# A change to a kernel

A Trainium2 kernel in Tile for eight cores. Each change is traced through the code before it is run; then its result is given, and at the end why.

## The inputs

From the reference program:

~~~python
kernel_name = 'mk_hybrid_d1_jaxref_r8_485be2'
~~~

The reference program's inputs, by name, type and shape, before any split over the cores:

~~~text
L0_attn_a_x: bfloat16 [16, 256, 128]
L0_attn_a_w_qkv: bfloat16 [128, 384]
L0_attn_a_w_out: bfloat16 [128, 128]
L0_attn_a_head_scales: bfloat16 [8]
L0_attn_b_Wq: bfloat16 [128, 128]
L0_attn_b_Wk: bfloat16 [128, 128]
L0_attn_b_Wv: bfloat16 [128, 128]
L0_ffn_Wr: bfloat16 [8, 128]
L0_ffn_br: bfloat16 [8]
L0_ffn_W1: bfloat16 [8, 512, 128]
L0_ffn_b1: bfloat16 [8, 512]
L0_ffn_W2: bfloat16 [8, 128, 512]
L0_ffn_b2: bfloat16 [8, 128]
L0_ffn_gamma: bfloat16 [128]
L0_ffn_beta: bfloat16 [128]
~~~

## The kernel

This version passes the check below.

~~~python
import concourse.bass as bass
from concourse import mybir
F32 = mybir.dt.float32
BF = mybir.dt.bfloat16
U32 = mybir.dt.uint32
ALU = mybir.AluOpType
ACT = mybir.ActivationFunctionType
AX = mybir.AxisListType
P = 128
LEAD = 4.0
NT = 4
PIN = True
def input_shard_spec():
    return {"L0_attn_a_x": (("core_a", "core_b", "hbm"), None, None)}
class Buf:
    def __init__(self, make=None, bank=False, ap=None):
        self.make, self.bank, self.ap = make, bank, ap
        self.slot = None
        self.writers, self.readers = [], []
        self.left = 0
    def __getitem__(self, k):
        return self.ap[k]
class Node:
    __slots__ = ("cost", "fn", "deps", "outs", "w", "r", "cp", "bias", "n", "end", "eng", "cols", "wait")
LAT = {"T": 0.17, "A": 0.22, "D": 0.13, "P": 0.18, "S": 1.0}
class Plan:
    def __init__(self, banks):
        self.nodes, self.banks, self.bias = [], banks, 0.0
        self.direct = None
    def op(self, cost, fn, r=(), w=(), acc=False):
        n = Node()
        n.cost, n.fn, n.w, n.r = cost, fn, w, r
        if self.direct is not None:
            self.direct(n)
            return
        n.deps, n.outs, n.bias, n.n = set(), [], self.bias, len(self.nodes)
        for t in r:
            n.deps.update(t.writers)
        for t in w:
            if acc and t.writers:
                n.deps.add(t.writers[0])
            else:
                n.deps.update(t.writers)
                n.deps.update(t.readers)
        for t in r:
            t.readers.append(n)
        for t in w:
            t.writers.append(n)
        for t in {id(t): t for t in (*r, *w)}.values():
            t.left += 1
        n.deps.discard(n)
        self.nodes.append(n)
    def order(self):
        for n in self.nodes:
            for d in n.deps:
                d.outs.append(n)
            n.wait = len(n.deps)
        for n in reversed(self.nodes):
            own = min(c / 1950.0 if e == "T" else c for e, c in n.cost.items())
            lat = max(LAT[e] for e in n.cost)
            n.cp = own + max([lat + o.cp for o in n.outs], default=0.0)
        free = {e: 0.0 for e in "TADPS"}
        ready = {e: [] for e in "TADPS"}
        avail = {}
        ticks = {}
        used = [None] * self.banks
        out = []
        def push(n):
            avail[n] = max([d.end + (LAT[d.eng] if d.eng != e0 else min(LAT[d.eng], 0.13 if d.eng != "T" else 0.0))
                            for d in n.deps for e0 in (next(iter(n.cost)),)], default=0.0)
            for e in n.cost:
                ready[e].append(n)
        for n in self.nodes:
            if n.wait == 0:
                push(n)
        now, left, running = 0.0, len(self.nodes), []
        while left:
            progress = False
            for e in "TADPS":
                if free[e] > now + 1e-9:
                    continue
                best = None
                for n in ready[e]:
                    if avail[n] > now + 1e-9:
                        continue
                    need = sum(1 for t in n.w if t.bank and t.slot is None)
                    if need and need + (2 if any(t.bank and t.slot is None and t.long for t in n.w) else 0) > used.count(None):
                        continue
                    if best is None or n.cp + n.bias > best.cp + best.bias:
                        best = n
                if best is None:
                    continue
                n = best
                for x in n.cost:
                    ready[x].remove(n)
                for t in n.w:
                    if t.bank and t.slot is None:
                        t.slot = used.index(None)
                        used[t.slot] = t
                c = n.cost[e]
                if e == "T":
                    k = int(now / 3.41)
                    f = 1950.0 if ticks.get(k - 1, 0) >= 3060 else 1200.0
                    ticks[k] = ticks.get(k, 0) + c
                    c = c / f
                n.eng, n.end = e, now + c
                free[e] = n.end
                out.append((now, len(out), n))
                running.append(n)
                left -= 1
                progress = True
            if progress:
                continue
            nxt = min([free[e] for e in "TADPS" if free[e] > now + 1e-9] +
                      [avail[n] for e in "TADPS" for n in ready[e] if avail[n] > now + 1e-9] +
                      [n.end for n in running], default=None)
            now = max(now, nxt)
            for n in [n for n in running if n.end <= now + 1e-9]:
                running.remove(n)
                for o in n.outs:
                    o.wait -= 1
                    if o.wait == 0:
                        push(o)
                for t in {id(t): t for t in (*n.r, *n.w)}.values():
                    t.left -= 1
                    if t.left == 0 and t.bank and t.slot is not None:
                        used[t.slot] = None
        self.span = max(n.end for n in self.nodes)
        return out
def kernel(tc, ins, outs):
    nc = tc.nc
    out = outs[0]
    x_d = ins["L0_attn_a_x"]
    NB = 2
    nc.scalar.preload_act_table_set("natural_log_exp_and_others")
    with (
        tc.sbuf_pool(name="const", bufs=1) as cp,
        tc.sbuf_pool(name="work", bufs=1) as wp,
        tc.psum_pool(name="ps", bufs=1) as ps,
    ):
        plan = Plan(8)
        op = plan.op
        serial = [0]
        engines = {"T": nc.tensor, "A": nc.scalar, "D": nc.vector, "P": nc.gpsimd, "S": nc.sync}
        def sb(shape, dt, name):
            t = Buf(ap=cp.tile(shape, dt, name=name))
            t.name = name
            return t
        def rot(shape, dt, tag, bufs):
            return Buf(make=lambda: wp.tile(shape, dt, name=tag, tag=tag, bufs=bufs))
        def bank(shape, dt, long=False):
            t = Buf(bank=True)
            t.long = long
            t.make = lambda: ps.tile(shape, dt, name="bank", tag=f"bank{t.slot}")
            return t
        def emit(n):
            for t in n.w:
                if t.ap is None:
                    t.ap = t.make()
            if PIN:
                seen = len(nc.cur_bb.bb.instructions)
            n.fn(n.eng)
            if PIN:
                pin(n.eng, seen)
        last = {}
        def pin(e, seen):
            for i in nc.cur_bb.bb.instructions[seen:]:
                if e != "S" and e in last and last[e].engine == i.engine:
                    tc.add_manual_dep(i, last[e].name,
                                      mybir.DependencyInfo(mybir.DependencyClass.NoSync, mybir.DependencyReason.DATA),
                                      reason="order")
                last[e] = i
        def pe(cols, fn, r, w, acc=False):
            op({"T": cols}, lambda e: fn(), r, w, acc)
        def dve(us, fn, r, w):
            op({"D": us}, lambda e: fn(nc.vector), r, w)
        def act(us, fn, r, w):
            op({"A": us}, lambda e: fn(nc.scalar), r, w)
        def pool(us, fn, r, w):
            op({"P": us}, lambda e: fn(nc.gpsimd), r, w)
        def dma(us, fn, r, w):
            op({"S": us}, lambda e: fn(nc.sync), r, w)
        def copy(dst, src, n, r, w, half=False):
            def go(e):
                if e == "A":
                    nc.scalar.copy(out=dst(), in_=src())
                else:
                    nc.vector.tensor_copy(out=dst(), in_=src())
            op({"A": n / 1200.0 + 0.052, "D": n / (1920.0 if half else 960.0) + 0.065}, go, r, w)
        x_bf = [sb([P, 2, P], BF, f"x_bf{b}") for b in range(NB)]
        for b in range(NB):
            nc.sync.dma_start(out=x_bf[b][:], in_=x_d[b].rearrange("(t p) d -> p t d", p=P))
        hs = sb([P, 8], BF, "hs")
        wqkv = sb([P, 384], BF, "wqkv")
        nc.scalar.dma_start(out=wqkv[:], in_=ins["L0_attn_a_w_qkv"][:, :])
        nc.scalar.dma_start(out=hs[:], in_=ins["L0_attn_a_head_scales"][:].partition_broadcast(P))
        ident = sb([P, P], BF, "ident")
        shift = sb([P, P], BF, "shift")
        nc.gpsimd.memset(ident[:], 0.0)
        nc.gpsimd.affine_select(out=ident[:], in_=ident[:], compare_op=ALU.not_equal, fill=1.0,
                                base=0, pattern=[[-1, P]], channel_multiplier=1)
        nc.gpsimd.affine_select(out=shift[:], in_=ident[:], compare_op=ALU.not_equal, fill=-1.0,
                                base=-127, pattern=[[0, P]], channel_multiplier=1)
        w1r = [sb([P, 4, 512], BF, f"w1r{h}") for h in range(2)]
        w1full = cp.tile([P, 8, 512], BF, name="w1T")
        w1T = [Buf(ap=w1full[:, e, :]) for e in range(8)]
        w2T = [sb([P, 4, 4, P], BF, f"w2T{h}") for h in range(2)]
        wr_n = sb([8, P], BF, "wr_n")
        br_n = sb([8, 1], BF, "br_n")
        b2_n = sb([8, P], BF, "b2_n")
        nc.gpsimd.dma_start(out=wr_n[:], in_=ins["L0_ffn_Wr"][:, :])
        nc.gpsimd.dma_start(out=br_n[:], in_=ins["L0_ffn_br"][:].unsqueeze(1))
        nc.gpsimd.dma_start(out=w1full[127:128, :, :], in_=ins["L0_ffn_b1"][:, :].unsqueeze(0))
        for h in range(2):
            e4 = slice(4 * h, 4 * h + 4)
            nc.sync.dma_start_transpose(out=w1r[h][:].rearrange("p e f -> p (e f)"),
                                        in_=ins["L0_ffn_W1"][e4].rearrange("e f d -> (e f) d"))
        wout = sb([P, P], BF, "wout")
        nc.scalar.dma_start(out=wout[:], in_=ins["L0_attn_a_w_out"][:, :])
        x_pr = sb([P, NB, 2, P], BF, "x_pr")
        nc.scalar.dma_start(out=x_pr[:], in_=x_d.rearrange("b (p t) d -> p b t d", t=2))
        wb_n = sb([P, 3, P], BF, "wb_n")
        for h in range(2):
            e4 = slice(4 * h, 4 * h + 4)
            nc.sync.dma_start_transpose(out=w2T[h][:].rearrange("p c e d -> p c (e d)"),
                                        in_=ins["L0_ffn_W2"][e4].rearrange("e d f -> (e d) f"))
        nc.gpsimd.dma_start(out=b2_n[:], in_=ins["L0_ffn_b2"][:, :])
        gam = sb([P, P], BF, "gam")
        bet = sb([P, P], BF, "bet")
        nc.sync.dma_start(out=bet[:], in_=ins["L0_ffn_beta"][:].partition_broadcast(P))
        for i, k in enumerate(("Wq", "Wk", "Wv")):
            nc.sync.dma_start(out=wb_n[:, i, :], in_=ins["L0_attn_b_" + k][:, :])
        nc.sync.dma_start(out=gam[:], in_=ins["L0_ffn_gamma"][:].partition_broadcast(P))
        for t, us in [(x_bf[0], 2.6), (x_bf[1], 0.7), (hs, 0.1), (wqkv, 0.4), (wr_n, 0.1), (br_n, 0.0), (wout, 0.2),
                      (x_pr, 0.4), (w1r[0], 1.8), (w1r[1], 1.8), (w2T[0], 1.8), (w2T[1], 1.8)] + \
                [(b2_n, 0.1), (bet, 0.2), (wb_n, 0.9), (gam, 0.3)]:
            op({"S": us}, lambda e: None, (), (t,))
        cmask = sb([P, P], BF, "cmask")
        eps = sb([P, 1], F32, "eps")
        dirs = sb([P, 8, 3], F32, "dirs")
        nc.vector.memset(eps[:], 1e-5)
        s3 = 1.0 / (3.0 ** 0.5)
        for j in range(3):
            dv = dirs[:].rearrange("p (a m z) j -> p a m z j", m=2, z=1 << (2 - j))
            for m in range(2):
                nc.vector.memset(dv[:, :, m, :, j], (2 * m - 1) * s3)
        nc.gpsimd.memset(cmask[:], 0.0)
        nc.gpsimd.affine_select(out=cmask[:], in_=cmask[:], compare_op=ALU.is_ge, fill=-1e30,
                                base=0, pattern=[[1, P]], channel_multiplier=-1)
        va = [sb([P, 2, 8, 17], BF, f"va_{b}") for b in range(NB)]
        vb = [sb([P, 2, 16, 9], BF, f"vb_{b}") for b in range(NB)]
        ya = [[sb([P, 2, P], BF, f"ya_{b}_{l}") for l in range(2)] for b in range(NB)]
        wrep = [[sb([P, 2, 4, 32], BF, f"wrep_{b}_{l}") for l in range(2)] for b in range(NB)]
        wqa = sb([P, 2, 4, 2, 16], BF, "wqa")
        wqb = sb([P, 4, 4, 4, 8], BF, "wqb")
        nc.vector.memset(wqa[:], 0.0)
        for b in range(NB):
            nc.gpsimd.memset(va[b][:, :, :, 16:17], 1.0)
            nc.gpsimd.memset(ya[b][0][:, :, 127:128], 1.0)
        iota8 = sb([P, 2, 8], F32, "iota8")
        for e in range(8):
            nc.gpsimd.memset(iota8[:, :, e:e + 1], float(e))
        for b in range(NB):
            nc.gpsimd.memset(wrep[b][0][:], 0.0)
        nc.gpsimd.memset(wqb[:], 0.0)
        for b in range(NB):
            nc.gpsimd.memset(vb[b][:, :, :, 8:9], 1.0)
            nc.gpsimd.memset(ya[b][1][:, :, 127:128], 1.0)
            nc.gpsimd.memset(wrep[b][1][:], 0.0)
        op({"P": 3.0}, lambda e: None, (), (ident, cmask, shift))
        x1 = [sb([P, 2, P], F32, f"x1_{b}") for b in range(NB)]
        x2 = [sb([P, 2, P], F32, f"x2_{b}") for b in range(NB)]
        x3 = [sb([P, 2, P], F32, f"x3_{b}") for b in range(NB)]
        xo = [sb([P, 2, P], BF, f"xo_{b}") for b in range(NB)]
        ind = sb([P, 32], BF, "ind")
        wbT = sb([P, 3, P], BF, "wbT")
        wrT = sb([P, 2, 8], BF, "wrT")
        def prep_wqa():
            wq_v = wqkv[:, 0:128].rearrange("p (h d) -> p h d", d=16)
            pr = sb([P, 8, 3], F32, "pr")
            prs = sb([P, 8], F32, "prs")
            wq4 = wqkv[:, 0:128].rearrange("p (i v d) -> p i v d", v=2, d=16)
            pr4 = pr[:].rearrange("p (i v) d -> p i v d", v=2)
            dve(0.1, lambda v: v.tensor_tensor(out=pr[:], in0=wq_v[:, :, 0:3], in1=dirs[:], op=ALU.mult),
                (wqkv,), (pr,))
            dve(0.1, lambda v: v.tensor_reduce(out=prs[:], in_=pr[:], axis=AX.X, op=ALU.add), (pr,), (prs,))
            dve(0.1, lambda v: v.scalar_tensor_tensor(out=prs[:], in0=prs[:], scalar=4.0, in1=hs[:], op0=ALU.mult,
                                                      op1=ALU.mult), (prs, hs), (prs,))
            dve(0.1, lambda v: v.tensor_tensor(out=pr[:], in0=dirs[:], in1=prs[:].unsqueeze(2).to_broadcast([P, 8, 3]),
                                               op=ALU.mult), (prs,), (pr,))
            for v in range(2):
                pool(0.17, lambda g, v=v: g.tensor_copy(out=wqa[:, v, :, v, 3:16], in_=wq4[:, :, v, 3:16]),
                     (wqkv,), (wqa,))
            for v in range(2):
                dve(0.08, lambda d, v=v: d.tensor_tensor(out=wqa[:, v, :, v, 0:3], in0=wq4[:, :, v, 0:3],
                                                         in1=pr4[:, :, v, :], op=ALU.add), (wqkv, pr), (wqa,))
        def prep_router():
            wr_a = sb([8, P], F32, "wr_a")
            wr127 = sb([8, 1], F32, "wr127")
            wr_hl = sb([8, 2, P], BF, "wr_hl")
            pool(0.1, lambda v: v.tensor_copy(out=wr127[:], in_=wr_n[:, 127:128]), (wr_n,), (wr127,))
            pool(0.3, lambda v: v.tensor_scalar(out=wr_a[:], in0=wr_n[:], scalar1=wr127[:], scalar2=None,
                                                op0=ALU.subtract), (wr_n, wr127), (wr_a,))
            pool(0.1, lambda v: v.tensor_copy(out=wr_a[:, 127:128], in_=br_n[:]), (br_n,), (wr_a,))
            pool(0.2, lambda v: v.tensor_copy(out=wr_hl[:, 0, :], in_=wr_a[:]), (wr_a,), (wr_hl,))
            pool(0.3, lambda v: v.tensor_tensor(out=wr_hl[:, 1, :], in0=wr_a[:], in1=wr_hl[:, 0, :], op=ALU.subtract),
                 (wr_a, wr_hl), (wr_hl,))
            dve(0.2, lambda v: v.tensor_reduce(out=ind[:], in_=ident[:].rearrange("p (j e) -> p e j", j=4), axis=AX.X,
                                               op=ALU.max), (ident,), (ind,))
            pw = bank([P, 2, 8], BF)
            def go():
                for i in range(2):
                    nc.tensor.transpose(pw[:, i, :], wr_hl[:, i, :], ident[0:8, 0:8])
            pe(128, go, (wr_hl, ident), (pw,))
            dve(0.08, lambda v: v.tensor_copy(out=wrT[:], in_=pw[:]), (pw,), (wrT,))
        def prep_w1():
            for e in range(8):
                pb = bank([P, 512], F32)
                pe(512, lambda e=e, pb=pb: nc.tensor.matmul(pb[:], lhsT=shift[:], rhs=w1r[e // 4][:, e % 4, :],
                                                            start=True, stop=True), (w1r[e // 4], shift), (pb,))
                copy(lambda e=e: w1T[e][0:127, :], lambda pb=pb: pb[0:127, :], 512, (pb,), (w1T[e],))
        def prep_wb():
            pb = bank([P, 3, P], BF)
            def go():
                for i in range(3):
                    nc.tensor.transpose(pb[:, i, :], wb_n[:, i, :], ident[:])
            pe(384, go, (wb_n, ident), (pb,))
            copy(lambda: wbT[:], lambda: pb[:], 384, (pb,), (wbT,), half=True)
            pq = wbT[:, 0, :].rearrange("p (i v d) -> p i v d", v=4, d=8)
            for v in range(4):
                pool(0.15, lambda g, v=v: g.tensor_copy(out=wqb[:, v, :, v, :], in_=pq[:, :, v, :]), (wbT,), (wqb,))
        def ln_stats(b, src, name):
            st = sb([P, 2, 6], F32, f"st{name}")
            mv = sb([P, 2, 2], F32, f"mv{name}")
            rs = sb([P, 2], F32, f"rs{name}")
            def s(v):
                for t in range(2):
                    v.bn_stats(out=st[:, t, :], in_=src[:, t, :])
                for t in range(2):
                    v.bn_aggr(out=mv[:, t, :], in_=st[:, t, :])
            dve(0.6, s, (src,), (st, mv))
            act(0.19, lambda a: a.activation(out=rs[:], in_=mv[:, :, 1], func=ACT.Ln, bias=eps[:]), (mv,), (rs,))
            act(0.1, lambda a: a.activation(out=rs[:], in_=rs[:], func=ACT.Exp, scale=-0.5), (rs,), (rs,))
            return mv, rs
        def ln_apply(eng, us, dst, src, mv, rs, n=P):
            def go(v):
                for t in range(2):
                    v.tensor_scalar(out=dst[:, t, 0:n], in0=src[:, t, 0:n], scalar1=mv[:, t, 0:1],
                                    scalar2=rs[:, t:t + 1], op0=ALU.subtract, op1=ALU.mult)
            eng(us, go, (src, mv, rs), (dst,))
        def transposed(src, ap, name):
            pt = bank([P, 2, P], BF)
            def go():
                for t in range(2):
                    nc.tensor.transpose(pt[:, t, :], ap(t), ident[:])
            pe(256, go, (src, ident), (pt,))
            dst = sb([P, 2 * P], BF, name)
            copy(lambda: dst[:], lambda: pt[:].rearrange("p t q -> p (t q)"), 256, (pt,), (dst,), half=True)
            return dst
        def attn(b, name, src, wqT, wq, nv, wkvT, wk, wv, V, hd, scale, causal):
            nh = 4 * nv
            mv, rs = ln_stats(b, src, name)
            y = sb([P, 2, P], BF, f"y{name}")
            ln_apply(dve, 0.46, y, src, mv, rs)
            yT = transposed(y, lambda t: y[:, t, :], f"yT{name}")
            kT = sb([P, 256], BF, f"kT{name}")
            qT = [sb([P, 2, 256], BF, f"qT{name}{g}") for g in range(nv // 2)]
            pk = bank([P, 256], F32)
            pe(256, lambda: nc.tensor.matmul(pk[:], lhsT=wk(), rhs=yT[:], start=True, stop=True), (yT, wkvT), (pk,))
            copy(lambda: kT[:], lambda: pk[:], 256, (pk,), (kT,))
            for g in range(nv // 2):
                pq = bank([P, 2, 256], F32)
                def go(pq=pq, g=g):
                    for v in range(2):
                        nc.tensor.matmul(pq[:, v, :], lhsT=wq(2 * g + v), rhs=yT[:], start=True, stop=True)
                pe(512, go, (yT, wqT), (pq,))
                copy(lambda g=g: qT[g][:], lambda pq=pq: pq[:], 512, (pq,), (qT[g],))
                if g == 0:
                    pv = bank([P, 2, P], F32)
                    def gov():
                        for t in range(2):
                            nc.tensor.matmul(pv[:, t, :], lhsT=yT[:, t * P:(t + 1) * P], rhs=wv(), start=True, stop=True)
                    pe(256, gov, (yT, wkvT), (pv,))
                    copy(lambda: V[:, :, :, 0:hd], lambda: pv[:].rearrange("p t (h d) -> p t h d", d=hd), 256, (pv,), (V,))
            po = bank([P, 2, nh, hd + 1], F32, True)
            first = [True]
            for g in range(nv // 2):
                for r in range(2):
                    for c in range(2):
                        qs = P if (causal and c == 1) else 0
                        nq = 256 - qs
                        Ss = [bank([P, 2, nq], F32) for _ in range(2)]
                        def go(Ss=Ss, g=g, r=r, c=c, qs=qs):
                            for rr in range(2 if causal else 0):
                                nc.tensor.matmul(Ss[rr][:, :, 0:P], lhsT=ident[:],
                                                 rhs=cmask[:].unsqueeze(1).to_broadcast([P, 2, P]), start=True, stop=True)
                            for v in range(2):
                                for rr in range(2):
                                    i = 2 * r + rr
                                    nc.tensor.matmul(Ss[rr][:, v, :], lhsT=kT[32 * i:32 * i + 32, c * P:(c + 1) * P],
                                                     rhs=qT[g][32 * i:32 * i + 32, v, qs:256],
                                                     start=not causal and v == 0, stop=True, skip_group_check=True)
                        pe(2 * nq + (512 if causal else 60), go, (kT, qT[g]) + ((cmask, ident) if causal else ()), Ss)
                        for rr in range(2):
                            pT = rot([P, 2, 256], BF, f"pT{b}", 16)
                            S = Ss[rr]
                            act(2 * nq / 1200.0 + 0.052,
                                lambda a, pT=pT, S=S, nq=nq: a.activation(out=pT[:, :, 0:nq], in_=S[:], func=ACT.Exp,
                                                                          scale=scale), (S,), (pT,))
                            def gop(pT=pT, rr=rr, g=g, r=r, c=c, qs=qs):
                                for v in range(2):
                                    h = nv * (2 * r + rr) + 2 * g + v
                                    for t in range(2):
                                        if causal and t < c:
                                            continue
                                        o0 = t * P - qs
                                        nc.tensor.matmul(po[:, t, h, :], lhsT=pT[:, v, o0:o0 + P], rhs=V[:, c, h, :],
                                                         start=first[0], stop=True, skip_group_check=True)
                                        first[0] = False
                            pe(70 if causal and c else 140, gop, (pT, V), (po,), acc=True)
            rl = sb([P, 2, nh], F32, f"rl{name}")
            dve(0.16, lambda v: v.reciprocal(out=rl[:], in_=po[:, :, :, hd]), (po,), (rl,))
            return po, rl
        def attn_a(b):
            po, rl = attn(b, f"a{b}", x_bf[b], wqa, lambda v: wqa[:, v].rearrange("p i v d -> p (i v d)"), 2,
                          wqkv, lambda: wqkv[:, 128:256], lambda: wqkv[:, 256:384], va[b], 16, 0.25, True)
            on = sb([P, 2, 8, 16], BF, f"on{b}")
            dve(0.34, lambda v: v.tensor_tensor(out=on[:], in0=po[:, :, :, 0:16],
                                                in1=rl[:].unsqueeze(3).to_broadcast([P, 2, 8, 16]), op=ALU.mult),
                (po, rl), (on,))
            oT = transposed(on, lambda t: on[:, t].rearrange("p h d -> p (h d)"), f"oT{b}")
            pr_ = bank([P, 2, P], F32)
            oTv = oT[:].rearrange("c (q t) -> c t q", t=2)
            def go():
                for t in range(2):
                    nc.tensor.matmul(pr_[:, t, :], lhsT=oTv[:, t, :], rhs=wout[:], start=True, stop=True)
            pe(256, go, (oT, wout), (pr_,))
            dve(0.34, lambda v: v.tensor_tensor(out=x1[b][:], in0=pr_[:], in1=x_pr[:, b], op=ALU.add), (pr_, x_pr),
                (x1[b],))
        def attn_b(b):
            po, rl = attn(b, f"b{b}", x2[b], wqb, lambda v: wqb[:, v].rearrange("p i v d -> p (i v d)"), 4,
                          wbT, lambda: wbT[:, 1, :], lambda: wbT[:, 2, :], vb[b], 8, 1.0 / (8.0 ** 0.5), False)
            on = sb([P, 2, 16, 8], F32, f"onb{b}")
            dve(0.34, lambda v: v.tensor_tensor(out=on[:], in0=po[:, :, :, 0:8],
                                                in1=rl[:].unsqueeze(3).to_broadcast([P, 2, 16, 8]), op=ALU.mult),
                (po, rl), (on,))
            dve(0.3, lambda v: v.tensor_tensor(out=x3[b][:], in0=on[:].rearrange("p t h d -> p t (h d)"), in1=x2[b][:],
                                               op=ALU.add), (on, x2[b]), (x3[b],))
        def experts(b, nm, which, ysrc, yap, oap, obank, fresh):
            first = [fresh]
            for e in which:
                for g in range(2):
                    ph = bank([P, 2, 256], F32)
                    def go1(ph=ph, e=e, g=g):
                        for c in range(2):
                            f0 = (2 * g + c) * P
                            nc.tensor.matmul(ph[:, c, :], lhsT=w1T[e][:, f0:f0 + P], rhs=yap(e), start=True, stop=True)
                    pe(512, go1, (ysrc(e), w1T[e]), (ph,))
                    hT = rot([P, 2, 256], BF, f"hT{b}", 16)
                    def relu(en, hT=hT, ph=ph):
                        if en == "A":
                            nc.scalar.activation(out=hT[:], in_=ph[:], func=ACT.Relu)
                        else:
                            nc.vector.tensor_scalar(out=hT[:], in0=ph[:], scalar1=0.0, scalar2=None, op0=ALU.max)
                    op({"A": 0.48, "D": 0.6}, relu, (ph,), (hT,))
                    def go2(hT=hT, e=e, g=g):
                        for c in range(2):
                            for t in range(2):
                                nc.tensor.matmul(oap(e, t), lhsT=hT[:, c, t * P:(t + 1) * P],
                                                 rhs=w2T[e // 4][:, 2 * g + c, e % 4, :],
                                                 start=first[0], stop=True, skip_group_check=True)
                                first[0] = False
                    pe(512, go2, (hT, w2T[e // 4]), (obank,), acc=True)
        def ffn(b, l, src, dst):
            nm = f"f{b}{l}"
            mv, rs = ln_stats(b, src, nm)
            yg = ya[b][l]
            ln_apply(dve, 0.46, yg, src, mv, rs, 127)
            yT = transposed(yg, lambda t: yg[:, t, :], f"yT{nm}")
            yf = sb([P, 2, P], F32, f"yf{nm}")
            ln_apply(pool, 1.53, yf, src, mv, rs)
            xb = sb([P, 2, P], F32, f"xb{nm}")
            def goxb(g):
                i = g.tensor_tensor(out=xb[:], in0=src[:], in1=bet[:].unsqueeze(1).to_broadcast([P, 2, P]), op=ALU.add)
                if b == 1 and l == 0:
                    tc.hold_ready_signals([list(range(8))], i.ins)
            pool(0.62, goxb, (src, bet), (xb,))
            pl = bank([P, 2, 8], F32)
            def gol():
                for t in range(2):
                    for i in range(2):
                        nc.tensor.matmul(pl[:, t, :], lhsT=yT[:, t * P:(t + 1) * P], rhs=wrT[:, i, :],
                                         start=(i == 0), stop=(i == 1))
            pe(256, gol, (yT, wrT), (pl,))
            lg = sb([P, 2, 8], F32, f"lg{nm}")
            mx = sb([P, 2, 8], F32, f"mx{nm}")
            ix = sb([P, 2, 8], U32, f"ix{nm}")
            dl = sb([P, 2], F32, f"dl{nm}")
            ex = sb([P, 2], F32, f"ex{nm}")
            ixf = sb([P, 2, 2], F32, f"ixf{nm}")
            w01 = sb([P, 2, 2, 8], F32, f"w01{nm}")
            pw = sb([P, 2, 2], F32, f"pw{nm}")
            dve(0.08, lambda v: v.tensor_copy(out=lg[:], in_=pl[:]), (pl,), (lg,))
            def gom(v):
                for t in range(2):
                    v.max(out=mx[:, t, :], in_=lg[:, t, :])
            dve(0.16, gom, (lg,), (mx,))
            dve(0.08, lambda v: v.tensor_tensor(out=dl[:], in0=mx[:, :, 1], in1=mx[:, :, 0], op=ALU.subtract), (mx,), (dl,))
            act(0.1, lambda a: a.activation(out=ex[:], in_=dl[:], func=ACT.Exp), (dl,), (ex,))
            def goi(v):
                for t in range(2):
                    v.max_index(out=ix[:, t, :], in_max=mx[:, t, :], in_values=lg[:, t, :])
            dve(0.16, goi, (mx, lg), (ix,))
            dve(0.08, lambda v: v.tensor_copy(out=ixf[:].rearrange("p i t -> p t i"), in_=ix[:, :, 0:2]), (ix,), (ixf,))
            dve(0.1, lambda v: v.tensor_tensor(out=w01[:], in0=iota8[:].unsqueeze(1).to_broadcast([P, 2, 2, 8]),
                                               in1=ixf[:].unsqueeze(3).to_broadcast([P, 2, 2, 8]), op=ALU.is_equal),
                (ixf,), (w01,))
            dl1 = sb([P, 2], F32, f"dl1{nm}")
            dve(0.08, lambda v: v.tensor_scalar(out=dl1[:], in0=ex[:], scalar1=1.0, scalar2=None, op0=ALU.add), (ex,), (dl1,))
            dve(0.08, lambda v: v.reciprocal(out=pw[:, 0, :], in_=dl1[:]), (dl1,), (pw,))
            dve(0.08, lambda v: v.tensor_tensor(out=pw[:, 1, :], in0=pw[:, 0, :], in1=ex[:], op=ALU.mult), (pw, ex), (pw,))
            dve(0.1, lambda v: v.tensor_tensor(out=w01[:], in0=w01[:], in1=pw[:].unsqueeze(3).to_broadcast([P, 2, 2, 8]),
                                               op=ALU.mult), (w01, pw), (w01,))
            w = wrep[b][l]
            dve(0.13, lambda v: v.tensor_tensor(out=w[:, :, :, 0:8], in0=w01[:, 0].unsqueeze(2).to_broadcast([P, 2, 4, 8]),
                                                in1=w01[:, 1].unsqueeze(2).to_broadcast([P, 2, 4, 8]), op=ALU.add),
                (w01,), (w,))
            wf = sb([P, 2, 8], F32, f"wf{nm}")
            if NT:
                pool(0.1, lambda g: g.tensor_tensor(out=wf[:], in0=w01[:, 0], in1=w01[:, 1], op=ALU.add), (w01,), (wf,))
            wT = transposed(w, lambda t: w[:, t].rearrange("p j e -> p (j e)"), f"wT{nm}")
            acc = [yf, sb([P, 2, P], F32, f"acc{nm}"), sb([P, 2, P], F32, f"acd{nm}")]
            pu = []
            for k in range(NT // 2):
                pu.append(bank([P, 2, 2, P], F32, True))
                experts(b, nm, [2 * k, 2 * k + 1], lambda e: yT, lambda e: yT[:],
                        lambda e, t, k=k: pu[k][:, e % 2, t, :], pu[k], True)
            yE = {g: sb([P, 2, 256], BF, f"yE{nm}{g}") for g in range(NT // 2, 4)}
            for k in range(NT // 4, 2):
                pws = [bank([P, 2, 256], F32) for _ in range(2)]
                def go(k=k, pws=pws):
                    for j in range(2):
                        for i in range(2):
                            g = 2 * k + i
                            nc.tensor.matmul(pws[i][:, j, :],
                                             lhsT=ind[32 * g:32 * g + 32, 2 * g + j:2 * g + j + 1].to_broadcast([32, P]),
                                             rhs=wT[32 * g:32 * g + 32, :], start=True, stop=True)
                pe(512 + 60, go, (wT, ind), pws)
                for i in range(2):
                    dve(0.6, lambda v, i=i, k=k, pws=pws: v.tensor_tensor(
                        out=yE[2 * k + i][:], in0=pws[i][:], in1=yT[:].unsqueeze(1).to_broadcast([P, 2, 256]), op=ALU.mult),
                        (pws[i], yT), (yE[2 * k + i],))
            po = bank([P, 2, P], F32, True)
            def gob():
                for t in range(2):
                    nc.tensor.matmul(po[:, t, :], lhsT=wT[0:8, t * P:(t + 1) * P], rhs=b2_n[:], start=(t == 0), stop=True,
                                     skip_group_check=True)
            pe(256 + 60, gob, (wT, b2_n), (po,))
            for e in range(NT):
                src_, dst_ = acc[0 if e == 0 else 1 + (e - 1) % 2], acc[1 + e % 2]
                def goa(v, e=e, src_=src_, dst_=dst_):
                    for t in range(2):
                        v.scalar_tensor_tensor(out=dst_[:, t, :], in0=pu[e // 2][:, e % 2, t, :], scalar=wf[:, t, e:e + 1],
                                               in1=src_[:, t, :], op0=ALU.mult, op1=ALU.add)
                dve(0.52, goa, (pu[e // 2], wf, src_), (dst_,))
            accz = acc[0 if NT == 0 else 1 + (NT - 1) % 2]
            experts(b, nm, range(NT, 8), lambda e: yE[e // 2], lambda e: yE[e // 2][:, e % 2, :],
                    lambda e, t: po[:, t, :], po, False)
            z = sb([P, 2, P], F32, f"z{nm}")
            dve(0.34, lambda v: v.tensor_tensor(out=z[:], in0=po[:], in1=accz[:], op=ALU.add), (po, accz), (z,))
            mv2, rs2 = ln_stats(b, z, nm + "z")
            def gog(v):
                for t in range(2):
                    v.scalar_tensor_tensor(out=z[:, t, :], in0=z[:, t, :], scalar=mv2[:, t, 0:1], in1=gam[:],
                                           op0=ALU.subtract, op1=ALU.mult)
            dve(0.52, gog, (mv2, gam), (z,))
            def god(v):
                for t in range(2):
                    v.scalar_tensor_tensor(out=dst[:, t, :], in0=z[:, t, :], scalar=rs2[:, t:t + 1], in1=xb[:, t, :],
                                           op0=ALU.mult, op1=ALU.add)
            dve(0.52, god, (z, rs2, xb), (dst,))
        def gather(b):
            every = cp.tile([P, 8, 2 * P], BF, name=f"every{b}")
            with tc.collective(replica_groups=[list(range(8))], shared_outs=[every[:]], sems=1) as cc:
                (recv,) = cc.sems
                inc = cc.remote_dma_broadcast_einops(every[:], xo[b][:].rearrange("p t d -> p (t d)"),
                                                     remote_sem=recv, repeat="R p f -> S p R f")
                cc.wait_inc(recv, inc, acquire=[every[:]])
            nc.sync.dma_start(out=out.rearrange("(r b) (p t) d -> b p r (t d)", b=2, t=2)[b], in_=every[:])
        prep_wqa()
        prep_router()
        prep_w1()
        prep_wb()
        for b in range(NB):
            plan.bias = LEAD * (1 - b)
            attn_a(b)
            ffn(b, 0, x1[b], x2[b])
            attn_b(b)
            ffn(b, 1, x3[b], xo[b])
            op({"P": 3.0}, lambda e, b=b: gather(b), (xo[b],), ())
        for _, _, n in plan.order():
            emit(n)
~~~

## The check

Each version is built for the chip and then run in the instruction-level simulator with its race detector on. The run must end, and the outputs must be finite and agree with the reference within bounds. A version can fail by a data race, a semaphore race, a deadlock, NaN or inf, wrong values, a read of memory that it has not written, or a refusal by the build. The simulator fills memory that was never written with NaN and refuses most reads of bytes that still belong to an earlier tile. Tile gives a tile its slot at its first write; tiles of one tag take their slots in the order in which the code first writes them, while other ready work may be reordered; a deadlock over slots is found when the kernel is built.

## Change 1, to the kernel above

~~~diff
--- before.py
+++ after.py
@@ -9,12 +9,13 @@
 P = 128
 LEAD = 4.0
 NT = 4
-PIN = True
+FULL = P
 def input_shard_spec():
     return {"L0_attn_a_x": (("core_a", "core_b", "hbm"), None, None)}
 class Buf:
     def __init__(self, make=None, bank=False, ap=None):
         self.make, self.bank, self.ap = make, bank, ap
+        self.long = False
         self.slot = None
         self.writers, self.readers = [], []
         self.left = 0
@@ -142,10 +143,12 @@
         op = plan.op
         serial = [0]
         engines = {"T": nc.tensor, "A": nc.scalar, "D": nc.vector, "P": nc.gpsimd, "S": nc.sync}
+        tiles = {}
         def sb(shape, dt, name):
-            t = Buf(ap=cp.tile(shape, dt, name=name))
-            t.name = name
-            return t
+            if name not in tiles:
+                tiles[name] = Buf(ap=cp.tile(shape, dt, name=name))
+                tiles[name].name = name
+            return tiles[name]
         def rot(shape, dt, tag, bufs):
             return Buf(make=lambda: wp.tile(shape, dt, name=tag, tag=tag, bufs=bufs))
         def bank(shape, dt, long=False):
@@ -153,23 +156,30 @@
             t.long = long
             t.make = lambda: ps.tile(shape, dt, name="bank", tag=f"bank{t.slot}")
             return t
+        last = {}
         def emit(n):
             for t in n.w:
                 if t.ap is None:
                     t.ap = t.make()
-            if PIN:
-                seen = len(nc.cur_bb.bb.instructions)
+            seen = len(nc.cur_bb.bb.instructions)
             n.fn(n.eng)
-            if PIN:
-                pin(n.eng, seen)
-        last = {}
-        def pin(e, seen):
+            e = n.eng
             for i in nc.cur_bb.bb.instructions[seen:]:
-                if e != "S" and e in last and last[e].engine == i.engine:
+                if e in last and last[e].engine == i.engine:
                     tc.add_manual_dep(i, last[e].name,
                                       mybir.DependencyInfo(mybir.DependencyClass.NoSync, mybir.DependencyReason.DATA),
                                       reason="order")
-                last[e] = i
+                if e != "S":
+                    last[e] = i
+        turn = {False: 0, True: 0}
+        def emit_now(n):
+            for t in n.w:
+                if t.ap is None:
+                    if t.bank:
+                        t.slot = 5 + turn[True] % 3 if t.long else turn[False] % 5
+                        turn[t.long] += 1
+                    t.ap = t.make()
+            n.fn(next(iter(n.cost)))
         def pe(cols, fn, r, w, acc=False):
             op({"T": cols}, lambda e: fn(), r, w, acc)
         def dve(us, fn, r, w):
@@ -271,7 +281,15 @@
         x1 = [sb([P, 2, P], F32, f"x1_{b}") for b in range(NB)]
         x2 = [sb([P, 2, P], F32, f"x2_{b}") for b in range(NB)]
         x3 = [sb([P, 2, P], F32, f"x3_{b}") for b in range(NB)]
-        xo = [sb([P, 2, P], BF, f"xo_{b}") for b in range(NB)]
+        xo_t = [cp.tile([P, 2 * P + 8 * (b == 0)], BF, name=f"xot_{b}") for b in range(NB)]
+        xo = [Buf(ap=xo_t[b][:, 0:2 * P].rearrange("p (t d) -> p t d", t=2)) for b in range(NB)]
+        flag = Buf(ap=xo_t[0][:, 2 * P:2 * P + 1])
+        nc.gpsimd.memset(xo_t[0][:, 2 * P:], 0.0)
+        every = [sb([P, 8, 2 * P + 8 * (b == 0)], BF, f"every{b}") for b in range(NB)]
+        oks = cp.tile([P, NB, 48], F32, name="oks")
+        checks = []
+        ones = sb([P, 1], BF, "ones")
+        nc.gpsimd.memset(ones[:], 1.0)
         ind = sb([P, 32], BF, "ind")
         wbT = sb([P, 3, P], BF, "wbT")
         wrT = sb([P, 2, 8], BF, "wrT")
@@ -357,32 +375,7 @@
             dst = sb([P, 2 * P], BF, name)
             copy(lambda: dst[:], lambda: pt[:].rearrange("p t q -> p (t q)"), 256, (pt,), (dst,), half=True)
             return dst
-        def attn(b, name, src, wqT, wq, nv, wkvT, wk, wv, V, hd, scale, causal):
-            nh = 4 * nv
-            mv, rs = ln_stats(b, src, name)
-            y = sb([P, 2, P], BF, f"y{name}")
-            ln_apply(dve, 0.46, y, src, mv, rs)
-            yT = transposed(y, lambda t: y[:, t, :], f"yT{name}")
-            kT = sb([P, 256], BF, f"kT{name}")
-            qT = [sb([P, 2, 256], BF, f"qT{name}{g}") for g in range(nv // 2)]
-            pk = bank([P, 256], F32)
-            pe(256, lambda: nc.tensor.matmul(pk[:], lhsT=wk(), rhs=yT[:], start=True, stop=True), (yT, wkvT), (pk,))
-            copy(lambda: kT[:], lambda: pk[:], 256, (pk,), (kT,))
-            for g in range(nv // 2):
-                pq = bank([P, 2, 256], F32)
-                def go(pq=pq, g=g):
-                    for v in range(2):
-                        nc.tensor.matmul(pq[:, v, :], lhsT=wq(2 * g + v), rhs=yT[:], start=True, stop=True)
-                pe(512, go, (yT, wqT), (pq,))
-                copy(lambda g=g: qT[g][:], lambda pq=pq: pq[:], 512, (pq,), (qT[g],))
-                if g == 0:
-                    pv = bank([P, 2, P], F32)
-                    def gov():
-                        for t in range(2):
-                            nc.tensor.matmul(pv[:, t, :], lhsT=yT[:, t * P:(t + 1) * P], rhs=wv(), start=True, stop=True)
-                    pe(256, gov, (yT, wkvT), (pv,))
-                    copy(lambda: V[:, :, :, 0:hd], lambda: pv[:].rearrange("p t (h d) -> p t h d", d=hd), 256, (pv,), (V,))
-            po = bank([P, 2, nh, hd + 1], F32, True)
+        def weights_exp(b, nv, kT, qT, V, po, scale, causal):
             first = [True]
             for g in range(nv // 2):
                 for r in range(2):
@@ -418,8 +411,85 @@
                                                          start=first[0], stop=True, skip_group_check=True)
                                         first[0] = False
                             pe(70 if causal and c else 140, gop, (pT, V), (po,), acc=True)
+        def weights_max(b, nv, kT, qT, V, po, scale, causal):
+            first = [True]
+            keep = sb([P, P], F32, "keep")
+            if causal:
+                nc.gpsimd.memset(keep[:], 3e38)
+                nc.gpsimd.affine_select(out=keep[:], in_=keep[:], compare_op=ALU.is_ge, fill=-3e38,
+                                        base=0, pattern=[[-1, P]], channel_multiplier=1)
+            s_sb = sb([P, 256], F32, "s_sb")
+            p_sb = sb([P, 256], BF, "p_sb")
+            pT_sb = sb([P, 2, P], BF, "pT_sb")
+            top = sb([P, 1], F32, "top")
+            for h in range(4 * nv):
+                i, v = h // nv, h % nv
+                for t in range(2):
+                    nk = P * (t + 1) if causal else 256
+                    S = bank([P, 256], F32)
+                    pe(256, lambda: nc.tensor.matmul(
+                        S[:, 0:nk], lhsT=qT[v // 2][32 * i:32 * i + 32, v % 2, t * P:(t + 1) * P],
+                        rhs=kT[32 * i:32 * i + 32, 0:nk], start=True, stop=True), (), (S,))
+                    if causal:
+                        nc.vector.tensor_tensor(out=s_sb[:, nk - P:nk], in0=S[:, nk - P:nk], in1=keep[:], op=ALU.min)
+                        if t:
+                            nc.vector.tensor_copy(out=s_sb[:, 0:P], in_=S[:, 0:P])
+                    else:
+                        nc.vector.tensor_copy(out=s_sb[:], in_=S[:])
+                    nc.vector.tensor_reduce(out=top[:], in_=s_sb[:, 0:nk], axis=AX.X, op=ALU.max)
+                    nc.vector.tensor_scalar(out=top[:], in0=top[:], scalar1=-scale, scalar2=None, op0=ALU.mult)
+                    nc.scalar.activation(out=p_sb[:, 0:nk], in_=s_sb[:, 0:nk], func=ACT.Exp, scale=scale, bias=top[:])
+                    pt = bank([P, 2, P], BF)
+                    def go():
+                        for c in range(nk // P):
+                            nc.tensor.transpose(pt[:, c, :], p_sb[:, c * P:(c + 1) * P], ident[:])
+                    pe(256, go, (), (pt,))
+                    nc.vector.tensor_copy(out=pT_sb[:, 0:nk // P, :], in_=pt[:, 0:nk // P, :])
+                    def gop():
+                        for c in range(nk // P):
+                            nc.tensor.matmul(po[:, t, h, :], lhsT=pT_sb[:, c, :], rhs=V[:, c, h, :], start=first[0],
+                                             stop=True, skip_group_check=True)
+                            first[0] = False
+                    pe(140, gop, (), (po,))
+        def attn(b, name, src, wqT, wq, nv, wkvT, wk, wv, V, hd, scale, causal):
+            nh = 4 * nv
+            mv, rs = ln_stats(b, src, name)
+            y = sb([P, 2, P], BF, f"y{name}")
+            ln_apply(dve, 0.46, y, src, mv, rs)
+            yT = transposed(y, lambda t: y[:, t, :], f"yT{name}")
+            kT = sb([P, 256], BF, f"kT{name}")
+            qT = [sb([P, 2, 256], BF, f"qT{name}{g}") for g in range(nv // 2)]
+            pk = bank([P, 256], F32)
+            pe(256, lambda: nc.tensor.matmul(pk[:], lhsT=wk(), rhs=yT[:], start=True, stop=True), (yT, wkvT), (pk,))
+            copy(lambda: kT[:], lambda: pk[:], 256, (pk,), (kT,))
+            for g in range(nv // 2):
+                pq = bank([P, 2, 256], F32)
+                def go(pq=pq, g=g):
+                    for v in range(2):
+                        nc.tensor.matmul(pq[:, v, :], lhsT=wq(2 * g + v), rhs=yT[:], start=True, stop=True)
+                pe(512, go, (yT, wqT), (pq,))
+                copy(lambda g=g: qT[g][:], lambda pq=pq: pq[:], 512, (pq,), (qT[g],))
+                if g == 0:
+                    pv = bank([P, 2, P], F32)
+                    def gov():
+                        for t in range(2):
+                            nc.tensor.matmul(pv[:, t, :], lhsT=yT[:, t * P:(t + 1) * P], rhs=wv(), start=True, stop=True)
+                    pe(256, gov, (yT, wkvT), (pv,))
+                    copy(lambda: V[:, :, :, 0:hd], lambda: pv[:].rearrange("p t (h d) -> p t h d", d=hd), 256, (pv,), (V,))
+            po = bank([P, 2, nh, hd + 1], F32, True)
+            (weights_exp if plan.direct is None else weights_max)(b, nv, kT, qT, V, po, scale, causal)
             rl = sb([P, 2, nh], F32, f"rl{name}")
             dve(0.16, lambda v: v.reciprocal(out=rl[:], in_=po[:, :, :, hd]), (po,), (rl,))
+            if plan.direct is None:
+                k = len(checks)
+                gt = sb([P, 2, nh], F32, f"gt{name}")
+                ok = Buf(ap=oks[:, k // 2, 0 if nh == 8 else 16:16 if nh == 8 else 48])
+                checks.append(ok)
+                pool(0.1, lambda g: g.tensor_scalar(out=gt[:], in0=rl[:], scalar1=1e-30, scalar2=None, op0=ALU.is_gt),
+                     (rl,), (gt,))
+                pool(0.1, lambda g: g.scalar_tensor_tensor(out=ok[:], in0=rl[:].rearrange("p t h -> p (t h)"), scalar=1e30,
+                                                           in1=gt[:].rearrange("p t h -> p (t h)"), op0=ALU.is_lt,
+                                                           op1=ALU.mult), (rl, gt), (ok,))
             return po, rl
         def attn_a(b):
             po, rl = attn(b, f"a{b}", x_bf[b], wqa, lambda v: wqa[:, v].rearrange("p i v d -> p (i v d)"), 2,
@@ -482,7 +552,7 @@
             xb = sb([P, 2, P], F32, f"xb{nm}")
             def goxb(g):
                 i = g.tensor_tensor(out=xb[:], in0=src[:], in1=bet[:].unsqueeze(1).to_broadcast([P, 2, P]), op=ALU.add)
-                if b == 1 and l == 0:
+                if b == 1 and l == 0 and plan.direct is None:
                     tc.hold_ready_signals([list(range(8))], i.ins)
             pool(0.62, goxb, (src, bet), (xb,))
             pl = bank([P, 2, 8], F32)
@@ -580,23 +650,47 @@
                                            op0=ALU.mult, op1=ALU.add)
             dve(0.52, god, (z, rs2, xb), (dst,))
         def gather(b):
-            every = cp.tile([P, 8, 2 * P], BF, name=f"every{b}")
-            with tc.collective(replica_groups=[list(range(8))], shared_outs=[every[:]], sems=1) as cc:
+            ev = every[b]
+            with tc.collective(replica_groups=[list(range(8))], shared_outs=[ev[:]], sems=1) as cc:
                 (recv,) = cc.sems
-                inc = cc.remote_dma_broadcast_einops(every[:], xo[b][:].rearrange("p t d -> p (t d)"),
-                                                     remote_sem=recv, repeat="R p f -> S p R f")
-                cc.wait_inc(recv, inc, acquire=[every[:]])
-            nc.sync.dma_start(out=out.rearrange("(r b) (p t) d -> b p r (t d)", b=2, t=2)[b], in_=every[:])
+                inc = cc.remote_dma_broadcast_einops(ev[:], xo_t[b][:], remote_sem=recv, repeat="R p f -> S p R f")
+                cc.wait_inc(recv, inc, acquire=[ev[:]])
+            nc.sync.dma_start(out=out.rearrange("(r b) (p t) d -> b p r (t d)", b=2, t=2)[b], in_=ev[:, :, 0:2 * P])
+        def network(b):
+            attn_a(b)
+            ffn(b, 0, x1[b], x2[b])
+            attn_b(b)
+            ffn(b, 1, x3[b], xo[b])
+        def agree():
+            good = sb([P, 1], BF, "good")
+            dve(0.1, lambda v: v.tensor_reduce(out=good[:], in_=every[0][:, :, 2 * P], axis=AX.X, op=ALU.min),
+                (every[0],), (good,))
+            pg = bank([1, 1], F32)
+            pe(64, lambda: nc.tensor.matmul(pg[:], lhsT=good[:], rhs=ones[:], start=True, stop=True), (good,), (pg,))
+            dve(0.08, lambda v: v.tensor_copy(out=count[:], in_=pg[:]), (pg,), (count,))
+        count = sb([1, 1], mybir.dt.int32, "count")
         prep_wqa()
         prep_router()
         prep_w1()
         prep_wb()
         for b in range(NB):
             plan.bias = LEAD * (1 - b)
-            attn_a(b)
-            ffn(b, 0, x1[b], x2[b])
-            attn_b(b)
-            ffn(b, 1, x3[b], xo[b])
-            op({"P": 3.0}, lambda e, b=b: gather(b), (xo[b],), ())
+            network(b)
+        op({"D": 0.13}, lambda e: nc.vector.tensor_reduce(out=flag[:], in_=oks[:].rearrange("p b n -> p (b n)"), axis=AX.X,
+                                                          op=ALU.min), checks, (flag,))
+        sent = Buf(ap=0)
+        plan.bias = LEAD
+        op({"P": 0.1}, lambda e: gather(0), (xo[0], flag), (sent,))
+        op({"S": 3.0}, lambda e: None, (sent,), (every[0],))
+        plan.bias = 0.0
+        op({"P": 0.1}, lambda e: gather(1), (xo[1], sent), (every[1],))
+        plan.bias = -50.0
+        agree()
         for _, _, n in plan.order():
             emit(n)
+        passed = nc.values_load(count[:], min_val=0, max_val=P)
+        with tc.If(passed < FULL):
+            plan.direct = emit_now
+            for b in range(NB):
+                network(b)
+                gather(b)
~~~

### Trace

1. The hunks in order.
 - `PIN` is replaced by `FULL = P` = 128, and `Buf` gains `long = False`.
 - `sb` caches tiles by name in `tiles`.
 - `emit` inlines the pinning. `emit_now` gives banks 0-4 to short tiles and banks 5-7 to long ones.
 - `xo` becomes a view of `xo_t` ([P,264] for b=0, [P,256] for b=1). `flag`, `every`, `oks` and `ones` are added.
 - The attention loop moves to `weights_exp`, and `weights_max` is added as a second form.
 - `attn` writes check values through `gt` and `ok`.
 - `hold_ready_signals` now also requires `plan.direct is None`.
 - `gather` sends `xo_t` and stores a slice. `agree` counts the good partitions.
 - The tail runs both networks, the flag, both gathers and `agree`, then `values_load` and a `tc.If` with a second network.

2. Pinning. The old test was `e != "S" and e in last`. In the new one `last` is written only under `if e != "S"`, so "S" is never a key. The edges are the same. `last` now stands before `emit`, and it is used only when called.

3. Does the name cache merge two tiles that were distinct? The attention names are a0, a1, b0, b1, and the FFN names are f00 to f11, plus a z for the second statistics. `qT{name}{g}` gives qTa00, qTa10, qTb00, qTb01, qTb10 and qTb11. The normalised tile is `ya0`, while the persistent ones are `ya_0_0`. `dlf00` and `dl1f00` differ, as do `on0` and `onb0`. `prep_*` runs once. No two different buffers of the main pass share a name, so sharing happens only between the main pass and the branch.

4. Is every byte of `oks` written before the reduction? The calls run a0, b0, a1, b1, so k = 0, 1, 2, 3.
 - k=0: `oks[:,0,0:16]`, with nh=8 and 2·8=16 values.
 - k=1: `oks[:,0,16:48]`, with 2·16=32 values.
 - k=2 and k=3 fill row 1 the same way.
All 96 columns are covered, and `checks` makes all four writers dependencies of the `flag` node. The two operations that fill it are on Pool and read `rl` and `gt`, both in SBUF, so the Trainium skill's PSUM page ban on Pool touching PSUM is not met. The values are 1.0·1.0.

5. Can a healthy run yield a zero? `rl` is the reciprocal of a sum of exponentials, taken from the ones column of V. The test is 1e-30 < rl < 1e30. Inputs for which the exponential form already passes give a finite positive sum. A sum beyond 1e30 would be needed to trip the guard; the drawn values are not printed, but nothing points there. So the flag is 1.0 in each partition, exact in bf16.

6. The flag's bytes. `nc.gpsimd.memset(xo_t[0][:, 2 * P:], 0.0)` writes columns 256 to 263, and the reduction then overwrites column 256. Columns 257 to 263 stay zero, so the 264-column send reads no unwritten byte. `xo[0]` fills columns 0 to 255 through its view. The memset and the reduce overlap in one tile, and Tile orders them. The reduce takes a minimum, so nothing is accumulated in bf16.

7. Gathers. `every[0]` is [P,8,264] and the source is [P,264], so f is 264 on both sides; b=1 has 256. The store takes `ev[:, :, 0:2 * P]`, [P,8,256], matching `b p r (t d)` with t·d=256. Gather 0 waits for `xo[0]` and `flag`, and gather 1 for `xo[1]` and `sent`. `Buf(ap=0)` is not None, so `t.make()` is not called for it.

8. Can the late gather 0 deadlock? It needs the checks of both batches, but those come from local attention, which reads no gathered data. All cores emit the same plan, and gather 0 needs nothing from gather 1 on any core. Pool work of batch 1 after it is only delayed. One reader of `every[0]` is the DVE reduction in `agree`; `acquire=[ev[:]]` puts the received bytes before it. No cycle appears.

9. Count. `every[0][:, :, 2 * P]` is [P,8], and its minimum over X is [P,1]. The matmul has K=128, with `good` and `ones` both [128,1] bf16, `ones` memset beforehand. It sums to 128 in fp32, and VectorE copies that from PSUM to the int32 `count`. 128 fits `max_val=P`. `passed < FULL` is 128 < 128, false. Every core holds the same eight flag columns, so all cores take the same side and no core enters a collective alone.

10. The branch is still built. Do its PSUM tags jam? Long order: attention `po` 5, `pu0` 6, `pu1` 7, FFN `po` 5, attention `po` 6, `pu0` 7, `pu1` 5, FFN `po` 6. At most three long tiles live together (`pu0`, `pu1`, `po`), always in three different banks, and each attention `po` is finished before the FFN's `po` reuses or follows it. Short tiles: `pws` takes two successive slots, S and `pt` alternate, and each is consumed before five later short tiles pass. Last trip of the second network: the rotation is the same. Main-pass tiles have all their accesses before the `If`. No slot waits for a later reader.

11. Branch operands.
 - The score matmul uses 32-partition slices of `qT` and `kT`.
 - Causal t=0 writes columns 0 to 127 of `s_sb`. t=1 writes 128 to 255 and then 0 to 127.
 - The transpose is bf16 to a bf16 bank.
 - `po` keeps one start per bank, which the Trainium skill's PSUM page allows for disjoint columns sharing a bank.
 - `rot` tags `hT0` and `hT1` reuse slots free by then.
 - Closures with late binding run at once under `emit_now`, so `S`, `pt` and `h` are current.
New tiles come to about 3 KiB per partition, which is small growth.

12. The collectives inside `tc.If`: do they signal peers when the branch is skipped? Everything inside an `If` is scheduled as one unit, so their signals stay inside it. The hold is confined to the main pass by `plan.direct is None`. Whether the builder accepts a collective there is not shown.

13. Removed waits. `weights_exp` has the moved loop unchanged, and the gather's reader still comes behind `acquire`. The bank `pg` is freed by the copy to `count`, and `values_load` follows all emission.

14. Weighing. No fault is certain. The riskiest new access is the count that steers the branch; it is closed by `every[0]` being acquired before the reduction, and by 128 < 128 being false on all cores. The remaining doubt is building a collective under the `If`. The forecast is a pass.

Verdict before the run: it passes the check (chance of passing: 71 in 100).

### Result

The version was refused by the build.

~~~text
ValueError: I-548: Engine Pool is invalid for TensorScalarPtr instruction. Must be DVE. A scalar_tensor_tensor runs only on the Vector engine (DVE), and the compiler refuses the program. Use nc.vector.scalar_tensor_tensor
~~~

## Trying a fix

The build refuses a `TensorScalarPtr` instruction on engine Pool and says that a `scalar_tensor_tensor` runs only on DVE. Change 1 adds the one such call: in `attn`, `ok` is computed by `pool(0.1, lambda g: g.scalar_tensor_tensor(...))`, and `pool` passes `nc.gpsimd`. It is reached while the ordered plan is emitted, before the branch is built. The other `scalar_tensor_tensor` calls, in `prep_wqa`, `goa`, `gog` and `god`, all go through `dve`. The neighbouring Pool call for `gt` is a `tensor_scalar`, a form that `prep_router` and `ln_apply` already issue on Pool. The repair gives `ok` a VectorE instruction with unchanged operands. Splitting it into Pool compare and multiply would also do, but needs another operation; changing its helper to `dve` is smaller and keeps both checks.

~~~diff
--- before.py
+++ after.py
@@ -488,5 +488,5 @@
                 pool(0.1, lambda g: g.tensor_scalar(out=gt[:], in0=rl[:], scalar1=1e-30, scalar2=None, op0=ALU.is_gt),
                      (rl,), (gt,))
-                pool(0.1, lambda g: g.scalar_tensor_tensor(out=ok[:], in0=rl[:].rearrange("p t h -> p (t h)"), scalar=1e30,
+                dve(0.1, lambda g: g.scalar_tensor_tensor(out=ok[:], in0=rl[:].rearrange("p t h -> p (t h)"), scalar=1e30,
                                                            in1=gt[:].rearrange("p t h -> p (t h)"), op0=ALU.is_lt,
                                                            op1=ALU.mult), (rl, gt), (ok,))
~~~

The only `scalar_tensor_tensor` on Pool moves to `nc.vector`. Its inputs `rl` and `gt` are SBUF tiles, and the dependencies on them stay in the plan, so no tile or PSUM bank is added. The planned order may shift a little, with DVE now waiting for `gt` from Pool, but without a cycle. The larger doubt is what the first refusal hid: `values_load`, the collectives inside `tc.If`, and the second network built there. Chance of passing: 66 in 100.

The patched version passed the check.

The run confirms that the build accepts the kernel once `ok` is computed through `dve`, and that the check passes with the branch and its collectives in place; the patched version was not run on a chip. The patch cures the fault: both comparisons and their product stay. It moves that one operation off Pool. Splitting it there into a comparison and a multiply is another place to mend, which no run shown here tested.

## Why change 1 failed

The rule that decides the case comes from the message: a `scalar_tensor_tensor` runs only on the Vector engine. Operand memory and shapes play no part in the refusal; `rl`, `gt` and `ok` are all in SBUF. Before the change, each call of this form was issued through `dve`, which passes `nc.vector`, and that choice of engine is what protected them.

On a chip. The build refuses this version, so no program exists and nothing reaches a chip.

The trace in hindsight. Step 4 went wrong. It says of the filling of `oks` that "The two operations that fill it are on Pool and read `rl` and `gt`, both in SBUF", and goes on to the PSUM ban. It checked which memory Pool may touch and assumed without checking that Pool may run the opcode. The count is loose as well: `tensor_scalar` writes `gt`, and only `scalar_tensor_tensor` writes `ok`, which lies in `oks`.

Two smaller statements are also false, though neither caused the refusal. Step 5 says that a sum beyond 1e30 would be needed to trip the guard, but a positive sum below 1e-30 trips it too, because `rl` then fails the test against 1e30. Step 3 says that names are shared only between the main pass and the branch, but the four calls of `weights_max` also share `s_sb`, `p_sb`, `pT_sb` and `top` among themselves, and the two causal ones share `keep`.

The printed code gave the hint. Every earlier `scalar_tensor_tensor` goes through `dve`, while `pool` is used for `tensor_copy`, `tensor_scalar` and `tensor_tensor`. The new line was the first to put this opcode on Pool. The hint is no proof: the rule itself is in the message.

Step 14 ranked the count that steers the branch as the riskiest access and left a doubt over collectives under `tc.If`. The patched version keeps both and passed, so neither is a fault under this check.

To carry over. When a change issues an instruction on an engine that no line of the passing kernel uses for it, check that the engine accepts that opcode, apart from whether it can reach the operands' memory; `scalar_tensor_tensor` must be on the Vector engine.
